# Three probability buffers, one paired value-weighting step per unit, and the projection pieces moved into the spare query slot

A Trainium2 kernel in raw Bass, reviewed for correctness before it was run.

## The reference

~~~python
import numpy as np
import jax
import jax.numpy as jnp
def _softmax(x, axis=-1):
    return jax.nn.softmax(x, axis=axis)
def _gelu(x):
    return jax.nn.gelu(x, approximate=True)
def _silu(x):
    return jax.nn.silu(x)
def _sigmoid(x):
    return jax.nn.sigmoid(x)
def _layernorm(x, axis=-1, eps=1e-05):
    m = jnp.mean(x, axis=axis, keepdims=True)
    v = jnp.var(x, axis=axis, keepdims=True)
    return (x - m) / jnp.sqrt(v + eps)
def _scatter_add(tgt, idx, src, axis=0):
    return tgt.at[idx].add(src)
def _segment_sum(src, seg, n):
    return jax.ops.segment_sum(src, seg, n)
kernel_name = 'mk_seq_postln_d1_jaxref_r4_2717a1'
def setup_inputs(seed: int=0):
    np.random.seed(seed)
    _w = jnp.asarray
    def _L0_attn_setup():
        import jax, jax.numpy as jnp
        import numpy as np
        HIDDEN = 256
        HEADS = 16
        HEAD_DIM = HIDDEN // HEADS
        ROPE_BASE = 10000.0
        def _rope_cos_sin(seq_len, dim):
            inv_freq = 1.0 / ROPE_BASE ** (jnp.arange(0, dim, 2, dtype=jnp.float32) / dim)
            t = jnp.arange(seq_len, dtype=jnp.float32)
            freqs = jnp.einsum('i,j->ij', t, inv_freq)
            emb = jnp.concatenate([freqs, freqs], axis=-1)
            return (jnp.cos(emb), jnp.sin(emb))
        def _apply_rope(x, cos, sin):
            x1, x2 = (x[..., 0::2], x[..., 1::2])
            c = cos[..., :x1.shape[-1]]
            s = sin[..., :x1.shape[-1]]
            return jnp.concatenate([x1 * c - x2 * s, x1 * s + x2 * c], axis=-1)
        key = jax.random.key(seed)
        ks = jax.random.split(key, 9)
        B, S = (4, 512)
        lim = 1.0 / np.sqrt(HIDDEN)
        def lin(kw, kb):
            W = jax.random.uniform(kw, (HIDDEN, HIDDEN), jnp.float32, -lim, lim)
            b = jax.random.uniform(kb, (HIDDEN,), jnp.float32, -lim, lim)
            return (W, b)
        Wq, bq = lin(ks[0], ks[1])
        Wk, bk = lin(ks[2], ks[3])
        Wv, bv = lin(ks[4], ks[5])
        Wo, bo = lin(ks[6], ks[7])
        x = jax.random.normal(ks[8], (B, S, HIDDEN), jnp.float32)
        return {'x': x, 'Wq': Wq, 'bq': bq, 'Wk': Wk, 'bk': bk, 'Wv': Wv, 'bv': bv, 'Wo': Wo, 'bo': bo}
    _L0_attn_in = _L0_attn_setup()
    def _L0_ffn_setup():
        import jax, jax.numpy as jnp
        import numpy as np
        EPS = 1e-05
        def _quantize(W):
            gamma = jnp.mean(jnp.abs(W))
            return jnp.clip(jnp.round(W / (gamma + EPS)), -1.0, 1.0)
        key = jax.random.key(seed)
        k_x, k_w1, k_b1, k_w2, k_b2 = jax.random.split(key, 5)
        n_embd = 256
        d_ff = 4 * n_embd
        B, S = (4, 1024)
        bound1 = 1.0 / np.sqrt(n_embd)
        bound2 = 1.0 / np.sqrt(d_ff)
        x = jax.random.normal(k_x, (B, S, n_embd), dtype=jnp.float32)
        W1 = jax.random.uniform(k_w1, (d_ff, n_embd), jnp.float32, -bound1, bound1)
        b1 = jax.random.uniform(k_b1, (d_ff,), jnp.float32, -bound1, bound1)
        W2 = jax.random.uniform(k_w2, (n_embd, d_ff), jnp.float32, -bound2, bound2)
        b2 = jax.random.uniform(k_b2, (n_embd,), jnp.float32, -bound2, bound2)
        return {'x': x, 'W1': W1, 'b1': b1, 'W2': W2, 'b2': b2}
    _L0_ffn_in = _L0_ffn_setup()
    _d = {'L0_attn_x': _L0_attn_in['x'], 'L0_attn_Wq': _L0_attn_in['Wq'], 'L0_attn_bq': _L0_attn_in['bq'], 'L0_attn_Wk': _L0_attn_in['Wk'], 'L0_attn_bk': _L0_attn_in['bk'], 'L0_attn_Wv': _L0_attn_in['Wv'], 'L0_attn_bv': _L0_attn_in['bv'], 'L0_attn_Wo': _L0_attn_in['Wo'], 'L0_attn_bo': _L0_attn_in['bo'], 'L0_ffn_W1': _L0_ffn_in['W1'], 'L0_ffn_b1': _L0_ffn_in['b1'], 'L0_ffn_W2': _L0_ffn_in['W2'], 'L0_ffn_b2': _L0_ffn_in['b2']}
    _x0 = _d['L0_attn_x']
    _d['L0_attn_x'] = jax.random.normal(jax.random.fold_in(jax.random.key(seed), 1), (16, 1024, 256), dtype=_x0.dtype)
    del _x0
    return _d
def reference(L0_attn_x, L0_attn_Wq, L0_attn_bq, L0_attn_Wk, L0_attn_bk, L0_attn_Wv, L0_attn_bv, L0_attn_Wo, L0_attn_bo, L0_ffn_W1, L0_ffn_b1, L0_ffn_W2, L0_ffn_b2):
    def _L0_attn_ref(x, Wq, bq, Wk, bk, Wv, bv, Wo, bo):
        import jax, jax.numpy as jnp
        import numpy as np
        HIDDEN = 256
        HEADS = 16
        HEAD_DIM = HIDDEN // HEADS
        ROPE_BASE = 10000.0
        def _rope_cos_sin(seq_len, dim):
            inv_freq = 1.0 / ROPE_BASE ** (jnp.arange(0, dim, 2, dtype=jnp.float32) / dim)
            t = jnp.arange(seq_len, dtype=jnp.float32)
            freqs = jnp.einsum('i,j->ij', t, inv_freq)
            emb = jnp.concatenate([freqs, freqs], axis=-1)
            return (jnp.cos(emb), jnp.sin(emb))
        def _apply_rope(x, cos, sin):
            x1, x2 = (x[..., 0::2], x[..., 1::2])
            c = cos[..., :x1.shape[-1]]
            s = sin[..., :x1.shape[-1]]
            return jnp.concatenate([x1 * c - x2 * s, x1 * s + x2 * c], axis=-1)
        B, S, _ = x.shape
        scale = HEAD_DIM ** (-0.5)
        def proj(W, b):
            y = jnp.einsum('bsd,ed->bse', x, W) + b
            return y.reshape(B, S, HEADS, HEAD_DIM).transpose(0, 2, 1, 3)
        q = proj(Wq, bq)
        k = proj(Wk, bk)
        v = proj(Wv, bv)
        cos, sin = _rope_cos_sin(S, HEAD_DIM)
        cos = cos[None, None]
        sin = sin[None, None]
        q = _apply_rope(q, cos, sin) * scale
        k = _apply_rope(k, cos, sin)
        attn = jnp.einsum('bhsd,bhtd->bhst', q, k)
        attn = jax.nn.softmax(attn, axis=-1)
        out = jnp.einsum('bhst,bhtd->bhsd', attn, v)
        out = out.transpose(0, 2, 1, 3).reshape(B, S, HIDDEN)
        return jnp.einsum('bsd,ed->bse', out, Wo) + bo
    def _L0_ffn_ref(x, W1, b1, W2, b2):
        import jax, jax.numpy as jnp
        import numpy as np
        EPS = 1e-05
        def _quantize(W):
            gamma = jnp.mean(jnp.abs(W))
            return jnp.clip(jnp.round(W / (gamma + EPS)), -1.0, 1.0)
        Wq1 = _quantize(W1)
        Wq2 = _quantize(W2)
        h = jax.nn.relu(jnp.einsum('bsd,fd->bsf', x, Wq1) + b1)
        out = jnp.einsum('bsf,df->bsd', h, Wq2) + b2
        return out
    x = L0_attn_x
    x = _layernorm(x + _L0_attn_ref(x, L0_attn_Wq, L0_attn_bq, L0_attn_Wk, L0_attn_bk, L0_attn_Wv, L0_attn_bv, L0_attn_Wo, L0_attn_bo), axis=-1)
    x = _layernorm(x + _L0_ffn_ref(x, L0_ffn_W1, L0_ffn_b1, L0_ffn_W2, L0_ffn_b2), axis=-1)
    return x
_drawn_inputs = setup_inputs
def setup_inputs(seed=0):
    import zlib
    import numpy as np
    out = dict(_drawn_inputs(seed))
    spreads = {}
    factors = {'L0_attn_Wq': 8.0,
     'L0_attn_bq': 8.0,
     'L0_attn_Wk': 8.0,
     'L0_attn_bk': 8.0,
     'L0_attn_Wv': 4.871,
     'L0_ffn_b1': 21.642,
     'L0_ffn_b2': 64.0,
     'L0_attn_bv': 4.683,
     'L0_attn_bo': 2.807}
    for name, (base, spread) in spreads.items():
        noise = np.random.default_rng([zlib.crc32(name.encode()), seed]).standard_normal(out[name].shape)
        drawn = base * np.exp(spread * noise) if base else spread * noise
        out[name] = jnp.asarray(drawn.astype(out[name].dtype))
    for name, factor in factors.items():
        out[name] = (out[name] * factor).astype(out[name].dtype)
    return out
~~~

## The kernel before

This version passed the check below.

Parts that the change does not touch are left out, as marked.

~~~python
import numpy as np
import concourse.bass as bass
from concourse import mybir
from contextlib import ExitStack
B, S, D = 16, 1024, 256
H, HD = 16, 16
F = 1024
P = 128
G = 4
HG = H // G
TQ = S // G
TL = TQ // P
TT = S // P
KC = D // P
FT = F // P
QH = 2
NQ = S // QH
STEPS = QH * TT
VW = HD + 1
PARTS = 2
TERMS = 3
ROWS = TERMS * HD
MROWS = 2
UPPER = P // 2
RING = 3
SC_BANKS = 2
MS_BANKS = 3
HALF = HG // 2
Q_PARTS = [0, 0, 1]
K_PARTS = [0, 1, 0]
EPS = 1e-5
Q_SCALE = HD ** -0.5
NS1 = HG * TT * 2
OWN_STEPS = 4
HALF_TILES = NS1 // QH
IN_WAIT = 12
TERNARY_PIECES = 4
JOBS_BEHIND = ("e0", "o0", "v0", "t3a", "f0", "f2", "g0", "g2")
PROJ_JOBS = {1: [{2: "e0", 3: "e1", 4: "o0", 5: "o1", 6: "v0", 7: "v1"}],
             2: [{0: "e0", 1: "e1", 2: "o0", 3: "o1", 4: "v0", 5: "v1"}, {8: "e0", 9: "e1", 10: "o0", 11: "o1", 12: "v0", 13: "v1"}]}
TAIL_JOBS = {0: "t3a", 1: "t3b", 6: "t4", 8: "f0", 9: "f1", 10: "f2", 11: "f3", 12: "g0", 13: "g1", 14: "g2", 15: "g3"}
SPLIT_STEP = 14
SECOND_SPLIT_STEP = 5
RECIP_AT = (10, 3)
FIRST_RECIP_AT = (11, 3)
HEADS_SIDE_BY_SIDE = (0, 2, 1, 3)
LOW_STEPS = {61: 0, 62: 1}
FIRST_NORM = {(1, 1): "sum 0", (1, 2): "sum 1", (1, 3): "stats 0", (3, 2): "stats 1", (3, 3): "moments 0"}
SECOND_SUMS = {(15, 1): "sum 0", (15, 2): "sum 1"}
LAST_PERIOD = 11
LAST_JOBS = {0: "t3a", 1: "t3b", 6: "t4", 7: "f0", 8: "f1", 9: "f2", 10: "f3", 13: "g0", 14: "g1", 15: "g2", 16: "g3"}
LAST_FIRST_NORM = {(1, 1): "sum 0", (1, 2): "sum 1", (2, 1): "stats 0", (2, 3): "stats 1", (3, 0): "moments 0"}
LAST_SECOND_NORM = {(16, 1): "sum 0", (16, 2): "sum 1", (17, 1): "stats 0", (17, 3): "stats 1", (18, 0): "moments 0"}
LAST_RECIP_AT = (3, 3)
LAST_LOW_AT = (6, 2)
SECOND_NORM = {(6, 1): "stats 0", (8, 1): "stats 1", (8, 3): "moments 0"}
NORM_BEFORE_LAST = {(0, 1): "stats 0", (0, 3): "stats 1", (2, 0): "moments 0"}
MAXIMA_AT = {(OWN_STEPS, 0): "combine 1", (OWN_STEPS, 1): "turn 1",
             (OWN_STEPS + TT, 0): "combine 0", (OWN_STEPS + TT, 1): "turn 0"}
def projected(b, g):
    if b == 0 and g < 2:
        return [(1, 2 * g), (1, 2 * g + 1)]
    batch, quarter = (b + 1, g + 2) if g < 2 else (b + 2, g - 2)
    return [] if batch >= B else [(batch, quarter)]
def projected_next(b, g):
    return projected(b + (g + 1) // G, (g + 1) % G)[:1]
def half_at(b, g, qh):
    at = QH * g + qh
    return (at % G, at // G) if b == B - 1 else (g, qh)
def last_tail(k):
    return B - 2 + k // G, k % G
def last_tails_at(step):
    return [(k, step - LAST_PERIOD * k) for k in range(G + 2) if step >= LAST_PERIOD * k]
def last_jobs(step):
    return [("tail", last_tail(k), LAST_JOBS[r]) for k, r in last_tails_at(step) if r in LAST_JOBS]
def jobs_at(b, g, step, tail):
    if b == B - 1:
        return last_jobs(g * STEPS + step)
    found = projected(b, g)
    jobs = [("tail", (b - 1, g), TAIL_JOBS[step])] if tail and step in TAIL_JOBS else []
    return jobs + [("proj", at, table[step]) for at, table in zip(found, PROJ_JOBS.get(len(found), [])) if step in table]
def behind_last_pair(jobs):
    return len(jobs) == 1 and jobs[0][2] in JOBS_BEHIND
def without_maxima(b, g, st_):
    return (b, g) == (B - 1, G - 1) and st_ >= OWN_STEPS
def head_at(b, g, st_, j):
    return HEADS_SIDE_BY_SIDE[j] if without_maxima(b, g, st_) else j
def prepared(b, g):
    return (b - (g < G - 1), (g + 1) % G)
def maximum_tiles(b, g, n, last):
    own = 4 * OWN_STEPS
    if n < own:
        if b == g == 0:
            return FIRST_TILES[n]
        return [(b, g, NS1 - own + n, NS1 - own + n)]
    if last and g == G - 1:
        return []
    return [(b + (g + 1) // G, (g + 1) % G, n - own, n - own)]
def in_first_unit():
    begin, at, parts = HALF_TILES + IN_WAIT, HALF_TILES + IN_WAIT, []
    own = 4 * OWN_STEPS
    for n in range(own):
        tiles = []
        for i in [begin + n] + ([begin + own + n % 4] if n % 4 == n // 4 else []):
            tiles.append((0, 0, at, i))
            at += 1
        parts.append(tiles)
    return parts
FIRST_TILES = in_first_unit()
FIRST_ORDER = [*range(0, HALF_TILES, 2), *range(1, HALF_TILES, 2)]
# ... lines 111 to 126 left out
def build(nc, x, xt, wqk, bqk, wv, bvc, wo, bo, w1, b1, w2, b2, rope, ident, out):
# ... lines 128 to 130 left out
    ALU = mybir.AluOpType
    ACT = mybir.ActivationFunctionType
    AX = mybir.AxisListType
    qk_d = nc.dram_tensor("qk_parts", (B, 2, D, PARTS, S), fp32).ap()
    v_d = nc.dram_tensor("v_ones", (B, G, P, TT * HG * VW), fp32).ap()
    at_d = nc.dram_tensor("attention", (B, G, P, S), fp32).ap()
    rd_d = nc.dram_tensor("reciprocals", (B, G, H, TQ), fp32).ap()
    m_d = nc.dram_tensor("maxima", (B, G, QH, MROWS, HG * S), fp32).ap()
    with ExitStack() as ctx:
        def sb(name, shape, dt=fp32):
            return ctx.enter_context(nc.sbuf_tensor(name, shape, dt))
        def pb(name, shape):
            return ctx.enter_context(nc.psum_tensor(name, shape, fp32))
        def sem(name):
            return ctx.enter_context(nc.semaphore(name))
# ... lines 146 to 150 left out
        wo_sb = sb("wo_sb", [P, KC, D])
        wo_r = [sb(f"wo_r{i}", [P, KC, D], fp32r) for i in range(2)]
        w1_sb = sb("w1_sb", [P, KC, F], fp32r)
        w2_sb = sb("w2_sb", [P, FT, D], fp32r)
        b1_sb = sb("b1_sb", [P, FT])
        bvc_sb = sb("bvc_sb", [P, KC])
        bo_sb = sb("bo_sb", [P, D])
        b2_sb = sb("b2_sb", [P, D])
        cs_sb = sb("cs_sb", [P, 2, S])
        half_sb = sb("half_sb", [P, TL])
        eps_sb = sb("eps_sb", [P, TL])
        zeros = sb("zeros", [P, HG * TT])
        asum = sb("asum", [P, 2])
        thr = sb("thr", [P, 2, 2])
        xt_sb = sb("xt_sb", [P, KC, TQ])
        xt_r = [sb(f"xt_r{i}", [P, KC, TQ], fp32r) for i in range(2)]
        ev_sb = sb("ev_sb", [P, 2, TQ])
        od_sb = sb("od_sb", [P, 2, TQ])
        os_ = sb("os_", [P, 2, TQ])
        oc = sb("oc", [P, 2, TQ])
        rot = sb("rot", [P, 2, 2, TQ])
        parts = sb("parts", [P, 2, 2, PARTS, TQ], fp32r)
        v_st = sb("v_st", [P, G, TL, HG, VW])
        qa = [sb(f"qa{i}", [P, HALF, S], fp32r) for i in range(RING + 1)]
        ka = [sb(f"ka{i}", [P, HALF, S], fp32r) for i in range(RING + 1)]
        v_sb = [sb(f"v_sb{i}", [P, TT, HG, VW]) for i in range(2)]
        prob = [sb(f"prob{i}", [P, HG, NQ]) for i in range(2)]
        at_st = [sb(f"at_st{i}", [P, NQ]) for i in range(QH)]
        mxp = [sb(f"mxp{i}", [P, 2, HG * TT]) for i in range(2)]
        mx = sb("mx", [P, HG * TT])
        mxt = sb("mxt", [P, HG * TT])
        neg = sb("neg", [P, HG * TT])
        nm = sb("nm", [P, MROWS, HG * TT], fp32r)
        ao = sb("ao", [P, KC, TQ])
        ar = sb("ar", [P, KC, TQ], fp32r)
        den = sb("den", [P, H * TQ // P])
        rden = sb("rden", [P, H * TQ // P])
        att_t = sb("att_t", [P, KC, TQ], fp32r)
        xn = sb("xn", [P, TL, D])
        xb = sb("xb", [P, TL, D])
        y = sb("y", [P, TL, D])
        st = sb("st", [P, TL, 6])
        mv = sb("mv", [P, TL, 2])
        ve = sb("ve", [P, TL])
        rstd = sb("rstd", [P, TL])
        h1 = sb("h1", [P, TL, D])
        h1b = sb("h1b", [P, TL, D])
        h1_f = sb("h1_f", [P, KC * TQ])
# ... lines 199 to 207 left out
        wv_raw = os_[:, :, :].rearrange("p i t -> p (i t)")
        sc = [pb(f"sc{i}", [P, NQ]) for i in range(SC_BANKS)]
        ms = [pb(f"ms{i}", [P, 512]) for i in range(MS_BANKS)]
        ob = pb("ob", [P, NQ])
        job = [pb(f"job{i}", [P, 512]) for i in range(2)]
        free_banks = sc + ms
# ... lines 214 to 219 left out
        first_rot = [steady_rot, [part[:, :, :] for part in hid]] * 2
        first_parts = [parts, w1_sb[:, :, :].rearrange("p i (e a t) -> p i e a t", e=2, a=PARTS),
                       w2_sb[:, :, :].rearrange("p (i n) d -> p i (n d)", i=2).rearrange("p i (e a t) -> p i e a t", e=2, a=PARTS), parts]
        raw_again = [h1b[:, :, :].rearrange("p t f -> p (t f)"), h1_f[:, :], *(part[:, :, :].rearrange("p n t -> p (n t)") for part in hid),
                     *(part[:, :, :].rearrange("p t f -> p (t f)") for part in (xn, xb, y, y2))]
# ... lines 225 to 263 left out
        QK_DMAS = 2 * 2 * TERMS
# ... lines 265 to 273 left out
        three_from = B * G * HG * STEPS - HG * (G * STEPS - min(LOW_STEPS))
        def score_bank(n):
            if n < four_from:
                return sc[n % SC_BANKS]
# ... lines 278 to 310 left out
        def rotate_odd(wait, engine, b, g):
            tt = engine.tensor_tensor
            cos, sin = table_of(g)
            wait.wait_ge(s["odd_taken"], upto(b, g, 2, 2))
            tt(os_[:, :, :], od_sb[:, :, :], sin, ALU.mult).then_inc(s["products"], 1)
            tt(oc[:, :, :], od_sb[:, :, :], cos, ALU.mult).then_inc(s["products"], 1)
        def add_products(wait, engine, b, g, into=steady_rot, out_=parts):
            tt = engine.tensor_tensor
            wait.wait_ge(s["products"], upto(b, g, 4, 4))
# ... lines 320 to 326 left out
            tt(out_[:, :, 1, 0, :], into[1], oc[:, :, :], ALU.add)
            tt(into[0], into[0], os_[:, :, :], ALU.subtract).then_inc(s["roped"], 1)
            tt(into[1], into[1], oc[:, :, :], ALU.add).then_inc(s["roped"], 1)
        def split(wait, engine, b, g):
            tt = engine.tensor_tensor
            wait.wait_ge(s["roped"], upto(b, g, 2, 2))
            tt(parts[:, :, :, 1, :], rot[:, :, :, :], parts[:, :, :, 0, :], ALU.subtract).then_inc(s["parts_done"], 1)
        def load_side(queue, i, b, g, tokens, loaded):
            ring, order = ((qa, Q_PARTS), (ka, K_PARTS))[i]
# ... lines 336 to 342 left out
        def _(sp):
# ... lines 344 to 361 left out
            def first_heads_out(g):
                sp.wait_ge(s["parts_done"], g + 1)
                first_parts_out(g, 0, P // G)
            def first_parts_out(g, begin, end):
                for i in range(2):
                    sp.dma_start(qk_d[0, i].rearrange("(p e) a t -> p e a t", e=2)[begin:end, :, :, g * TQ:(g + 1) * TQ],
                                 first_parts[g][begin:end, i].bitcast(fp32)).then_inc(first_stored[g], 16)
            def proj_out(b, g):
                v_out(b, g)
# ... lines 371 to 374 left out
            def load_qk(b, g):
                if g == 0:
                    sp.wait_ge(s["v_stored"], upto(b, G, 16, 0))
                    sp.wait_ge(s["parts_stored"], parts_stored_before(b, G))
                wait_used(sp, s["s2_ready"], upto(b, g, HG * STEPS, (1 - RING) * HG * STEPS))
                load_rows(b, g, slice(0, S), qk_loaded[slot_of(b, g)])
            def load_v(b, g, qh=0):
# ... lines 382 to 396 left out
            def store_attention(b, g, qh):
                sp.wait_ge(s["o_taken"], upto(b, g, QH, qh + 1))
                unit_, into = half_at(b, g, qh)
                sp.dma_start(at_d[b, unit_, :, into * NQ:(into + 1) * NQ], at_st[qh][:, :]).then_inc(at_stored[qh], 16)
            def tail_in(b, g):
                if (b, g) != (B - 1, G - 1):
# ... lines 403 to 433 left out
            def tail_out(b, g):
                sp.wait_ge(s["res_done"], upto(b, g, 1, 1))
                sp.dma_start(out[b, g * TQ:(g + 1) * TQ].rearrange("(t p) f -> p t f", p=P), result_of(b, g)[:, :, :]
                             ).then_inc(s["out_stored"], 16)
            def unit(b, g, tail, first, tail_before):
                proj = projected(b, g)
                if len(proj) > 1:
# ... lines 441 to 464 left out
                for at in proj[-1:]:
                    proj_out(*at)
            def batch(b, tail=True, first=False, tail_before=True):
                for g in range(G):
                    unit(b, g, tail, first, tail_before)
# ... lines 470 to 472 left out
            def more_weights():
# ... lines 474 to 476 left out
                for j in range(HG):
                    rows = (H - HG + j) * HD
                    sp.dma_start(high_wo[32 * j:32 * j + HD], wo[rows:rows + HD]).then_inc(s["more_weights"], 16)
            def heads_in_upper(first, number):
                return at_d[B - 1].rearrange("g (j c) s -> (g j) c s", c=P // HG)[first:first + number, :, upper]
            def load_low():
# ... lines 483 to 508 left out
            def last_batch():
                b = B - 1
                for st_ in range(G * STEPS):
# ... lines 512 to 532 left out
                    if st_ == 6:
                        sp.wait_ge(s["s2_ready"], upto(b, 0, HG * STEPS, 0))
                        load_rows(b, G - 1, slice(0, S), qk_loaded[slot_of(b, G - 1)])
                    for k, r in last_tails_at(st_):
# ... lines 537 to 591 left out
            load_v(0, 0)
            sp.wait_ge(s["rows_set"], 2 * RING + 2)
            load_qk(0, 1)
            move_maxima(0, 0, 0)
# ... lines 596 to 611 left out
        def _(pe):
            halves = [0]
            turned = [0]
            begun = {}
            def in_halves(banks, terms, phase, first=True, last=True, tell=None):
                if phase == 1 and first:
                    if tell:
# ... lines 619 to 743 left out
            def mid_output(phase):
                if phase == 1:
                    pe.wait_ge(s["mid_done"], 1)
                    pe.wait_ge(s["more_weights"], 96)
                    pe.wait_ge(s["exp_done"], B * G * HG * STEPS)
                    pe.wait_ge(s["o_taken"], B * G * QH)
                outs = [None, None]
# ... lines 751 to 760 left out
            def turn_denominators():
                pe.wait_ge(s["o_taken"], B * G * QH)
                pe.wait_ge(s["exp_done"], B * G * HG * STEPS)
                for c in range(NQ // P):
                    last = nc.tensor.matmul(ms[2][:, HG * c:HG * (c + 1)], at_st[1][:, c * P:(c + 1) * P],
                                            id_sb[:, :].rearrange("p (j i) -> p j i", j=HG)[:, :, HD], start=True, stop=True)
                last.then_inc(s["den_turned"], 1)
            def spread_reciprocals():
                pe.wait_ge(s["den_inverted"], 1)
                pe.wait_ge(s["exp_done"], B * G * HG * STEPS)
                for c in range(NQ // P):
                    for j in range(HG):
# ... lines 773 to 784 left out
            def late_first(g, n, phase):
                pair = first_layer_at[g, n]
                if phase == 0:
                    pe.wait_ge(s["split_low"], upto(B - 1, g, 1, 1))
                    before = [at for at in first_layer_at if at < (g, n) and first_layer_at[at] == pair]
                    if before:
                        for side in ("even", "odd"):
                            pe.wait_ge(s[f"f_{side}_taken"], upto(B - 1, before[-1][0], FT // 2, before[-1][1] + 1))
                    elif pair != "job":
                        pe.wait_ge(s["t3_taken"], upto(B - 1, n + 3, TL, 0))
# ... lines 795 to 799 left out
            def late_second(g, part, phase):
# ... lines 801 to 803 left out
                if phase == (part if g == 2 else 0):
                    pe.wait_ge(s["hid_low"], upto(B - 1, g, FT // 2, hidden[-1] // 2 + 1))
                if first and pair == "turned":
                    pe.wait_ge(s["split_low"], upto(B - 1, G, 1, 0))
                elif first:
                    for side in ("even", "odd"):
                        pe.wait_ge(s[f"f_{side}_taken"], upto(B - 1, 3, FT // 2, 2))
                terms = [[(hid_r_of[g][low][:, f, (half ^ phase) * P:((half ^ phase) + 1) * P], w2_sb[:, f, :]) for half in range(2)]
                         for f in hidden for low in range(2)]
                cross([pair], [bank[:, 0:TQ] for bank in pairs_of[pair]], terms, phase, (0, 1) if first else (), last, "t6_ready" if last else None)
            def whole(job_, *args):
                for phase in range(2):
                    free = job_(*args[:3], phase, *args[3:])
                return free
            def maximum(tiles):
                for b, g, at, n in tiles:
                    unit_, j, qt, kh = operands_of(b, g, n)
                    if at == 0 or (b == B - 1 and at == HALF_TILES):
                        pe.wait_ge(qk_loaded[slot_of(b, unit_)], loads_of(b, unit_))
                    wait_used(pe, s["s1_taken"], upto(b, g, NS1, at + 1 - MS_BANKS))
                    nc.tensor.matmul(ms[upto(b, g, NS1, at) % MS_BANKS][:, :], operand(qa, b, unit_, j, ROWS)[:, qt * P:(qt + 1) * P],
                                     operand(ka, b, unit_, j, ROWS)[:, kh * 512:(kh + 1) * 512], start=True, stop=True
                                     ).then_inc(s["s1_ready"], 1)
            def scores(b, g, st_, j, tiles):
                qh, tt = st_ // TT, st_ % TT
                n = 4 * st_ + j
                if n % (HG * TT) == 0:
                    pe.wait_ge(s["m_loaded"], upto(b, g, QH * 32, (qh + 1) * 32))
                wait_used(pe, s["exp_done"], scores_before(upto(b, g, HG * STEPS, n)))
                if without_maxima(b, g, st_) and n == HG * OWN_STEPS:
                    pe.wait_ge(s["s1_taken"], B * G * NS1)
                unit_, half = half_at(b, g, qh)
                head = head_at(b, g, st_, j)
                nc.tensor.matmul(score_bank(upto(b, g, HG * STEPS, n))[:, :], operand(ka, b, unit_, head, ROWS + MROWS)[:, tt * P:(tt + 1) * P],
                                 operand(qa, b, unit_, head, ROWS + MROWS)[:, half * NQ:(half + 1) * NQ], start=True, stop=True
                                 ).then_inc(s["s2_ready"], 1)
                maximum(tiles)
            def weigh(b, g, st_, begin=0, end=NQ):
                qh, tt = st_ // TT, st_ % TT
                values = values_of(b, g, qh)
                if st_ == 0 or (b == B - 1 and tt == 0):
                    loaded = (g if b == B - 1 else g // 2) + 1
                    pe.wait_ge(v_loaded[values], b * 32 + loaded * 16)
                    if b == 0 and g == 0:
                        pe.wait_ge(s["ob_zero"], 1)
                pe.wait_ge(s["exp_done"], upto(b, g, HG * STEPS, HG * (st_ + 1)))
                if tt == 0:
                    wait_used(pe, s["o_taken"], upto(b, g, QH, qh))
                for j in range(HG):
                    last = nc.tensor.matmul(ob[32 * j:32 * j + VW, begin:end], v_sb[values][:, tt, j, :], prob[st_ % 2][:, j, begin:end],
                                            start=(tt == 0 and begin == 0), stop=(tt == TT - 1 and end == NQ))
                if end == NQ:
                    last.then_inc(s["pv_done"], 1)
            def weigh_before(b, g, st_, first, begin, end):
                if st_ > 0:
                    weigh(b, g, st_ - 1, begin, end)
                elif not (first and g == 0):
                    weigh(b + (g - 1) // G, (g - 1) % G, STEPS - 1, begin, end)
            def run(job_, free):
                stage, at, name = job_
                if stage == "proj":
                    return proj_job(*at, name[0], int(name[1]), free)
                if name[0] == "g":
                    part = int(name[1])
                    return second_layer(*at, part // 2, range(part % 2 * FT // 2, (part % 2 + 1) * FT // 2), free)
                if name[0] == "f":
                    return first_layer(*at, int(name[1]) // 2, int(name[1]) % 2, free)
                return tail_job(*at, name, int(name == "t3b"), free)
            def batch(b, tail=True, last=False, first=False):
                free = [("bias_folded", 1), ("thr_half", 1)] + ([("ternary_done", 2 * TERNARY_PIECES)] if b else []) + ([("t6_taken", upto(b, 0, TL, -G * TL))] if tail else [])
                for g in range(G):
                    nxt = not (last and g == G - 1)
                    for st_ in range(STEPS):
                        jobs = jobs_at(b, g, st_, tail)
                        behind = behind_last_pair(jobs)
                        tiles = [maximum_tiles(b, g, 4 * st_ + n, last) for n in range(4)]
                        for j in range(HG):
                            scores(b, g, st_, j, tiles[j])
                            if j == (3 if behind else 1):
                                for job_ in jobs:
                                    free = run(job_, free)
                            if j == 3 and last and g * STEPS + st_ in LOW_STEPS:
                                low_output(2, LOW_STEPS[g * STEPS + st_])
                            if jobs and j == (1 if behind else 3):
                                weigh_before(b, g, st_, first, 0, NQ)
                            elif not jobs and j % 2 == 1:
                                weigh_before(b, g, st_, first, j // 2 * (NQ // 2), (j // 2 + 1) * (NQ // 2))
                return free
            pe.wait_ge(s["ones_set"], 1)
            pe.wait_ge(s["weights_low"], 1)
            frees = {"e": [], "o": [], "v": []}
            for g in range(G):
                for kind in ("e", "o", "v"):
                    if (g, kind) == (0, "v"):
                        pe.wait_ge(s["weights_low"], 2)
                    frees[kind] = whole(proj_job, 0, g, kind, frees[kind], first_r[g], first_banks[kind])
            for name in ("even_taken", "odd_taken", "v_taken"):
                pe.wait_ge(s[name], 2 * G)
            pe.wait_ge(s["first_rows"], 16 * QK_DMAS)
            for i, n in enumerate(FIRST_ORDER):
                if i == HALF_TILES // 2:
                    pe.wait_ge(qk_loaded[0], loads_of(0, 0))
                if i == HALF_TILES // 2 + len(free_banks):
                    pe.wait_ge(s["abs_summed"], 2)
                    nc.tensor.matmul(job[0][:, 0:2], ones[:, :], asum[:, :], start=True, stop=True).then_inc(s["sums_ready"], 1)
                    pe.wait_ge(s["consts_loaded"], 96)
                    pe.wait_ge(s["bias_spread"], KC)
                    for c in range(KC):
                        last = nc.tensor.matmul(job[1][:, 0:D], y2[:, c, 0:P], wo_sb[:, c, :], start=(c == 0), stop=(c == KC - 1))
                    last.then_inc(s["bias_ready"], 1)
                wait_used(pe, s["s1_taken"], i + 1 - len(free_banks))
                j, qt, kh = tile_of(n)
                nc.tensor.matmul(free_banks[i % len(free_banks)][:, :], operand(qa, 0, 0, j, ROWS)[:, qt * P:(qt + 1) * P],
                                 operand(ka, 0, 0, j, ROWS)[:, kh * 512:(kh + 1) * 512], start=True, stop=True
                                 ).then_inc(s["s1_ready"], 1)
            pe.wait_ge(s["s1_taken"], HALF_TILES)
            pe.wait_ge(s["rows_set"], 2 * RING)
            maximum([(0, 0, n, n) for n in range(HALF_TILES, HALF_TILES + IN_WAIT)])
            batch(0, tail=False, first=True)
            batch(1)
            for b in range(2, B - 2):
                batch(b)
            batch(B - 2)
            frees = batch(B - 1, last=True)
            end = B - 1
            weigh(end, G - 1, STEPS - 1)
            frees = run(("tail", (end, 1), "f2"), frees)
            turn_denominators()
            mid_output(1)
            spread_reciprocals()
            frees = run(("tail", (end, 1), "f3"), frees)
            high_output(2, 1)
            mid_output(0)
            high_output(2, 0, last=True)
            low_output(3, 0)
            high_output(3, 0)
            frees = run(("tail", (end, 1), "g0"), frees)
            low_output(3, 1)
            high_output(3, 1, last=True)
            frees = run(("tail", (end, 1), "g1"), frees)
            turn_norm(2)
            frees = run(("tail", (end, 1), "g2"), frees)
            frees = run(("tail", (end, 1), "g3"), frees)
            late_first(2, 0, 0)
            turn_norm(3)
# ... lines 949 to 958 left out
            late_first(3, 2, 0)
            late_first(3, 1, 1)
            late_first(3, 2, 1)
            late_second(2, 0, 0)
            late_first(3, 3, 0)
            late_second(2, 0, 1)
            late_first(3, 3, 1)
            late_second(2, 1, 1)
            late_second(3, 0, 0)
            late_second(2, 1, 0)
            late_second(3, 1, 0)
            late_second(3, 0, 1)
            late_second(3, 1, 1)
        @block.scalar
        def _(act):
            def finish(job_):
                stage, at, name = job_
                {"proj": proj_job, "tail": tail_job}[stage](*at, name)
            def exps(b, g, st_, j):
                n = 4 * st_ + j
                act.wait_ge(s["s2_ready"], upto(b, g, HG * STEPS, n + 1))
                if j == 0 and not (b == 0 and g == 0 and st_ < 2):
                    act.wait_ge(s["pv_done"], upto(b, g, STEPS, st_ - 1))
                nc.scalar.activation(prob[st_ % 2][:, head_at(b, g, st_, j), :], score_bank(upto(b, g, HG * STEPS, n))[:, :], ACT.Exp
                                     ).then_inc(s["exp_done"], 1)
            def take_outputs(b, g, qh, begin=0, end=NQ):
                if begin == 0:
                    act.wait_ge(s["pv_done"], upto(b, g, STEPS, (qh + 1) * TT))
                    wait_used(act, at_stored[qh], upto(b, g, 16, 0))
                taken = nc.scalar.activation(at_st[qh][:, begin:end], ob[:, begin:end], ACT.Copy)
                if end == NQ:
                    taken.then_inc(s["o_taken"], 1)
            def split_first(g):
                act.wait_ge(first_loaded[g], 16)
                nc.scalar.activation(first_r[g][0][:, :, :], first_x[g][:, :, :], ACT.Copy).then_inc(s["xt_high"], 1)
            def round_first(g):
                act.wait_ge(s["roped"], 2 * g + 2)
                if g == G - 1:
                    act.wait_ge(first_stored[0], 32)
                for e in range(2):
                    done = nc.scalar.activation(first_parts[g][:, :, e, 0, :], first_rot[g][e], ACT.Copy)
                done.then_inc(s["first_high"], 1)
            def split_x(b, g):
                act.wait_ge(s["xt_loaded"], upto(b, g, 16, 16) - G * 16)
                wait_used(act, s["v_ready"], upto(b, g, 1, 0))
                nc.scalar.activation(xt_r[0][:, :, :], xt_sb[:, :, :], ACT.Copy).then_inc(s["xt_high"], 1)
            def proj_job(b, g, name, tiles=(0,), banks=job):
                if name == "v1":
                    act.wait_ge(s["v_ready"], upto(b, g, 1, 1))
                    wait_used(act, s["v_stored"], upto(b, g, 16, 0))
                    for tl in tiles:
                        done = nc.scalar.activation(
                            v_st[:, :, tl, :, 0:HD],
                            banks[tl][:, TQ:TQ + D].rearrange("p (g h c) -> p g h c", g=G, h=HG), ACT.Copy)
                    done.then_inc(s["v_taken"], len(tiles))
                elif name in ("e1", "o1"):
                    eo = "eo".index(name[0])
# ... lines 1016 to 1018 left out
                    for i in tiles:
                        done = nc.scalar.activation((ev_sb, od_sb)[eo][:, i, :], banks[i][:, 0:TQ], ACT.Identity,
                                                    bias=bqk_sb[:, i, eo:eo + 1], scale=(Q_SCALE, 1.0)[i])
                    done.then_inc(s[full + "_taken"], len(tiles))
            def take_hidden(b, g, n, tile):
                act.wait_ge(s["f_ready"], upto(b, g, FT // 2, n + 1))
# ... lines 1025 to 1043 left out
                    nc.scalar.activation(half_of(high, half), banks[half].rearrange("p (k i) -> p k i", i=UPPER),
                                         ACT.Copy).then_inc(s["h1_high"], 1)
            def take_last_hidden(g, n):
                bank = pairs_of[first_layer_at[g, n]][0][:, 0:TQ]
                act.wait_ge(s["f_ready"], upto(B - 1, g, FT // 2, n + 1))
                nc.scalar.activation(hid_r_of[g][0][:, 2 * n, :], bank, ACT.Relu, bias=b1_sb[:, 2 * n:2 * n + 1])
                act.wait_ge(s["hid_low"], upto(B - 1, 2, FT // 2, n + 1 if g == G - 1 else 0))
                nc.scalar.activation(hid_of[n][:, 0, :], bank, ACT.Relu, bias=b1_sb[:, 2 * n:2 * n + 1]
                                     ).then_inc(s["f_even_taken"], 1)
            def finish_rest(job_):
                stage, at, name = job_
                if name in ("f1", "f3"):
                    take_hidden(*at, int(name[1]), job[0][:, TQ:2 * TQ])
            def batch(b, tail=True, first=False):
                for g in range(G):
                    for st_ in range(STEPS):
                        taken = []
                        if st_ == TT + 1:
                            take_outputs(b, g, 0)
                        if st_ == 1 and not (first and g == 0):
                            taken = [(b + (g - 1) // G, (g - 1) % G, 1)]
                        in_pieces = jobs_at(b, g, 1, tail) and not behind_last_pair(jobs_at(b, g, 1, tail))
                        for at in taken:
                            take_outputs(*at, 0, NQ // 2 if in_pieces else NQ)
                        exps(b, g, st_, 0)
                        exps(b, g, st_, 1)
                        if in_pieces:
                            for at in taken:
                                take_outputs(*at, NQ // 2)
                        for job_ in jobs_at(b, g, st_, tail):
                            finish(job_)
                        if st_ == SPLIT_STEP:
                            for at in projected_next(b, g):
                                split_x(*at)
                        exps(b, g, st_, 2)
                        exps(b, g, st_, 3)
                        for job_ in jobs_at(b, g, st_, tail):
                            finish_rest(job_)
                        if st_ == SECOND_SPLIT_STEP:
                            for at in projected(b, g)[1:]:
                                split_x(*at)
            split_first(0)
            act.wait_ge(s["weights_loaded"], 48)
# ... lines 1087 to 1095 left out
            for g in range(G):
                for name in ("e1", "o1", "v1"):
                    proj_job(0, g, name, (0, 1), first_banks[name[0]])
                    if name == "o1":
# ... lines 1100 to 1103 left out
                        if g == G - 1:
                            for at in range(2):
                                act.wait_ge(first_stored[at], 32)
                            load_side(act, 0, 0, 0, slice(0, NQ), s["first_rows"])
            round_first(G - 1)
            for n in range(2):
                act.wait_ge(s[("w1_loaded", "w2_loaded")[n]], 16)
                wait_used(act, s["abs_summed"], n)
                nc.scalar.activation(scratch, prob[n][:, :, :].rearrange("p h q -> p (h q)"),
                                     ACT.Abs, accum_out=asum[:, n:n + 1]).then_inc(s["abs_summed"], 1)
            for at in range(2, G):
# ... lines 1115 to 1133 left out
        def _(dve):
# ... lines 1135 to 1260 left out
            def take_turned_low(b, g, banks, parts_):
                first = 2 * upto(b - (B - 2), g, 1, 0)
                for half in range(2):
                    dve.wait_ge(s["h1_high"], first + half + 1)
                    last = nc.vector.tensor_tensor(half_of(parts_[1], half), banks[half].rearrange("p (k i) -> p k i", i=UPPER),
                                                   half_of(parts_[0], half), ALU.subtract)
# ... lines 1267 to 1340 left out
            nc.vector.memset(mx[:, :], 0.0).then_inc(s["mx_cleared"], 1)
            def first_maxima(begin, end):
                for i in range(begin, end):
                    j, qt, kh = tile_of(FIRST_ORDER[i])
                    dve.wait_ge(s["s1_ready"], i + 1)
                    nc.vector.reduce_max(mxp[0][:, kh, j * TT + qt:j * TT + qt + 1], free_banks[i % len(free_banks)][:, :], AX.X).then_inc(s["s1_taken"], 1)
            nc.vector.memset(ob[:, :], 0.0).then_inc(s["ob_zero"], 1)
            nc.vector.memset(v_st[:, :, :, :, :].rearrange("p g t h c -> p (g t h c)"), 1.0)
            nc.vector.memset(ones[:, :], 1.0).then_inc(s["ones_set"], 1)
# ... lines 1350 to 1394 left out
            dve.wait_ge(s["den_turned"], 1)
            nc.vector.reciprocal(high_rden, ms[2][:, 0:HG * NQ // P]).then_inc(s["den_inverted"], 1)
            dve.wait_ge(s["spread_done"], 1)
            dve.wait_ge(s["o_taken"], B * G * QH)
# ... lines 1399 to 1686 left out
def rope_table():
# ... lines 1688 to 1693 left out
    return np.ascontiguousarray(np.tile(table, (H, 1, 1, 1)).astype(np.float32))
def kernel(**inputs):
# ... lines 1696 to 1721 left out
    args = [nc.dram_tensor(n, v.shape, mybir.dt.from_np(v.dtype), kind="ExternalInput").ap() for n, v in arrays.items()]
    args.append(nc.dram_tensor("out", (B, S, D), mybir.dt.float32, kind="ExternalOutput").ap())
# ... lines 1724 to 1727 left out
~~~

## The change

The change lets the tensor engine skip the value weighting at step 11 of each unit before the last batch, and run the weightings of steps 10 and 11 back to back at step 12. To hold the extra step, the probabilities rotate over three buffers, indexed by a global step number, and the exponentials wait only for the step that last used the same buffer. The third buffer is paid for by placing `parts` in `qa[RING]`, the query slot beyond the three-slot ring. The last batch keeps its old one-step schedule.

~~~diff
--- before.py
+++ after.py
@@ -31,8 +31,10 @@
 EPS = 1e-5
 Q_SCALE = HD ** -0.5
 NS1 = HG * TT * 2
 OWN_STEPS = 4
+PROBS = 3
+JOINED = (12,)
 HALF_TILES = NS1 // QH
 IN_WAIT = 12
 TERNARY_PIECES = 4
 JOBS_BEHIND = ("e0", "o0", "v0", "t3a", "f0", "f2", "g0", "g2")
@@ -78,10 +80,20 @@
         return last_jobs(g * STEPS + step)
     found = projected(b, g)
     jobs = [("tail", (b - 1, g), TAIL_JOBS[step])] if tail and step in TAIL_JOBS else []
     return jobs + [("proj", at, table[step]) for at, table in zip(found, PROJ_JOBS.get(len(found), [])) if step in table]
-def behind_last_pair(jobs):
-    return len(jobs) == 1 and jobs[0][2] in JOBS_BEHIND
+def joined(b, st_):
+    return b < B - 1 and st_ in JOINED
+def behind_last_pair(b, st_, jobs):
+    return joined(b, st_) or joined(b, st_ + 1) and len(jobs) == 0 or len(jobs) == 1 and jobs[0][2] in JOBS_BEHIND
+def step_number(b, g, st_):
+    return (b * G + g) * STEPS + st_
+def weighed_at(b, g, st_):
+    now = step_number(b, g, st_)
+    if now == 0 or joined(b, st_ + 1):
+        return []
+    before = now - (2 if joined(b, st_) else 1)
+    return [(n // (G * STEPS), n // STEPS % G, n % STEPS) for n in range(before, now)]
 def without_maxima(b, g, st_):
     return (b, g) == (B - 1, G - 1) and st_ >= OWN_STEPS
 def head_at(b, g, st_, j):
     return HEADS_SIDE_BY_SIDE[j] if without_maxima(b, g, st_) else j
@@ -168,14 +180,14 @@
         od_sb = sb("od_sb", [P, 2, TQ])
         os_ = sb("os_", [P, 2, TQ])
         oc = sb("oc", [P, 2, TQ])
         rot = sb("rot", [P, 2, 2, TQ])
-        parts = sb("parts", [P, 2, 2, PARTS, TQ], fp32r)
         v_st = sb("v_st", [P, G, TL, HG, VW])
         qa = [sb(f"qa{i}", [P, HALF, S], fp32r) for i in range(RING + 1)]
         ka = [sb(f"ka{i}", [P, HALF, S], fp32r) for i in range(RING + 1)]
         v_sb = [sb(f"v_sb{i}", [P, TT, HG, VW]) for i in range(2)]
-        prob = [sb(f"prob{i}", [P, HG, NQ]) for i in range(2)]
+        parts = qa[RING][:, :, :].rearrange("p h t -> p (h t)").rearrange("p (i e a t) -> p i e a t", i=2, e=2, a=PARTS)
+        prob = [sb(f"prob{i}", [P, HG, NQ]) for i in range(PROBS)]
         at_st = [sb(f"at_st{i}", [P, NQ]) for i in range(QH)]
         mxp = [sb(f"mxp{i}", [P, 2, HG * TT]) for i in range(2)]
         mx = sb("mx", [P, HG * TT])
         mxt = sb("mxt", [P, HG * TT])
@@ -849,17 +861,13 @@
                 pe.wait_ge(s["exp_done"], upto(b, g, HG * STEPS, HG * (st_ + 1)))
                 if tt == 0:
                     wait_used(pe, s["o_taken"], upto(b, g, QH, qh))
                 for j in range(HG):
-                    last = nc.tensor.matmul(ob[32 * j:32 * j + VW, begin:end], v_sb[values][:, tt, j, :], prob[st_ % 2][:, j, begin:end],
+                    last = nc.tensor.matmul(ob[32 * j:32 * j + VW, begin:end], v_sb[values][:, tt, j, :],
+                                            prob[step_number(b, g, st_) % PROBS][:, j, begin:end],
                                             start=(tt == 0 and begin == 0), stop=(tt == TT - 1 and end == NQ))
                 if end == NQ:
                     last.then_inc(s["pv_done"], 1)
-            def weigh_before(b, g, st_, first, begin, end):
-                if st_ > 0:
-                    weigh(b, g, st_ - 1, begin, end)
-                elif not (first and g == 0):
-                    weigh(b + (g - 1) // G, (g - 1) % G, STEPS - 1, begin, end)
             def run(job_, free):
                 stage, at, name = job_
                 if stage == "proj":
                     return proj_job(*at, name[0], int(name[1]), free)
@@ -874,21 +882,24 @@
                 for g in range(G):
                     nxt = not (last and g == G - 1)
                     for st_ in range(STEPS):
                         jobs = jobs_at(b, g, st_, tail)
-                        behind = behind_last_pair(jobs)
+                        behind = behind_last_pair(b, st_, jobs)
+                        due = weighed_at(b, g, st_)
                         tiles = [maximum_tiles(b, g, 4 * st_ + n, last) for n in range(4)]
                         for j in range(HG):
                             scores(b, g, st_, j, tiles[j])
                             if j == (3 if behind else 1):
                                 for job_ in jobs:
                                     free = run(job_, free)
                             if j == 3 and last and g * STEPS + st_ in LOW_STEPS:
                                 low_output(2, LOW_STEPS[g * STEPS + st_])
-                            if jobs and j == (1 if behind else 3):
-                                weigh_before(b, g, st_, first, 0, NQ)
-                            elif not jobs and j % 2 == 1:
-                                weigh_before(b, g, st_, first, j // 2 * (NQ // 2), (j // 2 + 1) * (NQ // 2))
+                            if (jobs or len(due) != 1) and j == (1 if behind else 3):
+                                for at in due:
+                                    weigh(*at)
+                            elif not jobs and len(due) == 1 and j % 2 == 1:
+                                for at in due:
+                                    weigh(*at, j // 2 * (NQ // 2), (j // 2 + 1) * (NQ // 2))
                 return free
             pe.wait_ge(s["ones_set"], 1)
             pe.wait_ge(s["weights_low"], 1)
             frees = {"e": [], "o": [], "v": []}
@@ -976,11 +987,11 @@
                 {"proj": proj_job, "tail": tail_job}[stage](*at, name)
             def exps(b, g, st_, j):
                 n = 4 * st_ + j
                 act.wait_ge(s["s2_ready"], upto(b, g, HG * STEPS, n + 1))
-                if j == 0 and not (b == 0 and g == 0 and st_ < 2):
-                    act.wait_ge(s["pv_done"], upto(b, g, STEPS, st_ - 1))
-                nc.scalar.activation(prob[st_ % 2][:, head_at(b, g, st_, j), :], score_bank(upto(b, g, HG * STEPS, n))[:, :], ACT.Exp
+                if j == 0:
+                    wait_used(act, s["pv_done"], step_number(b, g, st_) + 1 - PROBS)
+                nc.scalar.activation(prob[step_number(b, g, st_) % PROBS][:, head_at(b, g, st_, j), :], score_bank(upto(b, g, HG * STEPS, n))[:, :], ACT.Exp
                                      ).then_inc(s["exp_done"], 1)
             def take_outputs(b, g, qh, begin=0, end=NQ):
                 if begin == 0:
                     act.wait_ge(s["pv_done"], upto(b, g, STEPS, (qh + 1) * TT))
@@ -1061,9 +1072,9 @@
                         if st_ == TT + 1:
                             take_outputs(b, g, 0)
                         if st_ == 1 and not (first and g == 0):
                             taken = [(b + (g - 1) // G, (g - 1) % G, 1)]
-                        in_pieces = jobs_at(b, g, 1, tail) and not behind_last_pair(jobs_at(b, g, 1, tail))
+                        in_pieces = jobs_at(b, g, 1, tail) and not behind_last_pair(b, 1, jobs_at(b, g, 1, tail))
                         for at in taken:
                             take_outputs(*at, 0, NQ // 2 if in_pieces else NQ)
                         exps(b, g, st_, 0)
                         exps(b, g, st_, 1)
~~~

## The check

The check is the build for the chip, then a run in the instruction-level simulator with its race detector on. The run must end, and the outputs must be finite and agree with the reference within bounds. The ways it can end:

A. it passes
B. a data race: two accesses to the same memory (SBUF, PSUM or DRAM) that nothing orders, a PSUM bank conflict among them
C. a semaphore race: a wait that different increments can meet, or an increment or clear that is not ordered with a wait and can change what the wait sees
D. deadlock or hang: instructions wait on each other for ever, whether the build finds the cycle, the simulator stops, or the run times out
E. NaN or inf turns up in an output or on the way
F. wrong values: finite, but they differ from the reference by more than the check allows
G. a read of memory that was never written or still holds another tile's data, or an access out of bounds
H. the build refuses the kernel: no space, an operand or instruction that the hardware rules do not allow, or a check of the builder such as low-precision accumulation
I. the chip stops the program with an error

## The review, before the run

**Probability ring.** ACT writes `prob[step_number % 3]` and PE reads the same index in `weigh`.
- Step n overwrites the data of step n-3. `wait_used(act, s["pv_done"], step_number(b, g, st_) + 1 - PROBS)` waits for n-2 completions, so steps 0 to n-3 are finished.
- The global number carries the rotation over unit borders. 16 is not a multiple of 3, so a local step number would have failed there; both sides use the global one.
- The read side still waits for `exp_done` at `HG * (st_ + 1)`.

**Count of weightings.** `weighed_at` gives `[]` at step 11, steps 10 and 11 at step 12, and one step elsewhere.
- Step 0 of a unit takes step 15 of the unit before; global step 0 takes nothing.
- For b = 15, `joined` is false and every step takes its predecessor. The closing `weigh(end, G - 1, STEPS - 1)` handles step 1023.
- That is 1024 increments of `pv_done`, in order, from PE alone.
- With an empty or two-entry `due`, the first branch runs whole widths once, so there is no double weighting.

**Deadlock at the pair.**
- ACT at step 12 needs `pv_done` ≥ 10 within the unit. Step 9 was weighed at step 10, so this is met.
- PE at step 12 issues scores 0 and 1, which need the exponentials of step 11 heads 2 and 3. The waits for 44 and 48 exponentials inside the two `weigh` calls are then already met.
- ACT at step 13 needs 11, and step 12 supplies step 10 before its scores 2 and 3. No cycle appears.
- Jobs at step 12 are `g0`, `v0` or none. Running them after score 3 needs only exponentials 0 and 1, which ACT issues before `finish(job_)`.
- At step 11, `f3` or `o1` still runs after score 1, as before.

**Bank `ob`.** Start and stop depend on `tt`, `begin` and `end`. Steps 10 and 11 are `tt` 2 and 3, in the middle of a group. The takes at steps 9 and 1 fall away from the pair and keep their `pv_done` and `o_taken` waits. `in_pieces` asks about step 1, where `joined` is false for both 1 and 2.

**Relaxed ACT wait.** Scores issue after earlier weightings in PE order, so `s2_ready` still orders almost everything the old wait did. Only the prob buffers needed the rest, and three of them cover it.

**`parts` in `qa[RING]`.**
- Size: 2·2·2·256 = 2048 fp32r elements, exactly HALF·S. The net SBUF change is -8 KiB + 8 KiB. The view is an AP like the `w1_sb` and `w2_sb` entries of `first_parts`, so slicing and `bitcast` have precedent.
- Lifetime: `load_qk` waits on `s2_ready` for a ring of three, so slot 3 should serve only the last batch. The last projection is (15, 3), at b = 14, g = 1. A full-token load of batch 15 needs all its pieces in DRAM, and `load_qk` at g = 0 waits for `parts_stored_before(b, G)`. By the Trainium skill ("DMA: Bandwidth & Descriptors"), the full completion count means the transfer has finished. The store's read of `parts` therefore precedes the overwrite.
- Constant rows: `parts` covers all 128 partitions and would erase anything preset in `qa[RING]`. The scores put keys on the stationary side and queries on the moving side, and the maximum belongs to a query. So `qa` takes the reloaded maxima and `ka` the constant rows. Eight `rows_set` increments fit two partition halves of four `ka` slots.

**Startup.** Raw weights use `prob[0]` and `prob[1]` before any exponential; `prob[2]` is written before it is read. `first_parts` keeps its `first_stored` wait before reuse.

**Least trust.** The omitted alias definitions deserve it: a startup `scratch`, or a last-batch view such as `high_wo`, placed in `parts` or `qa[RING]` would now collide. A closing-phase alias of `prob[0]` that assumed step 1023 uses buffer 1 would too, since 1023 mod 3 is 0. The visible closing code waits for all of `o_taken`, which covers the final weighting. Nothing visible makes such an overlap.

Chances: A 0.71, B 0.11, C 0.01, D 0.04, E 0.01, F 0.06, G 0.02, H 0.03, I 0.01.

Forecast: A

## The result

The version passed the check. It also gave the right result on a Trainium2 chip.

## Why

No run with a part left out is shown. Before and after both passed, so the account below comes from the visible code, and the slips named are not run.

**Probability ring.** ACT writes and PE reads `prob[step_number(b, g, st_) % PROBS]`.
- Step n reuses the buffer of step n-3. ACT first does `wait_used(act, s["pv_done"], step_number(b, g, st_) + 1 - PROBS)`, which asks for n-2 completions, so steps 0 to n-3 are weighed.
- PE order gives the same cover a second time. Score 0 of step n is issued after `weigh` of step n-3 in every case, because the pair at 12 handles step 10 before the scores of 13. The wait on `s2_ready` therefore stands behind that weighing too.
- The slip that would break it is a local `st_ % PROBS` on both sides. Sixteen is not a multiple of three, so step 15 and global step 16 would both take buffer 0. ACT at step 16 waits for 14 completions only. PE weighs step 15 after scores 0 and 1 of step 16, so the exponentials could overwrite data still to be read.

**Each step weighed once.** `weighed_at` returns nothing at step 11, steps 10 and 11 at step 12, and the predecessor elsewhere; global step 0 has none.
- The last batch is excluded by `b < B - 1`. `weigh(end, G - 1, STEPS - 1)` closes it, which makes 1024 increments of `pv_done`, all from PE and in order.
- The test `joined(b, st_ + 1)` looks only inside a unit. A pair placed at step 0 would go wrong: step 15 would still weigh step 14, and step 0 would weigh 14 and 15.

**No cycle at the pair.** In PE order, step 12 runs scores 0 and 1, then `weigh` of 10 and 11, then scores 2 and 3, then any job.
- The weighings wait for exponentials of steps 10 and 11. ACT issues these before its step 12.
- ACT at step 12 needs 10 completions in the unit, and step 9 was weighed at PE's step 10. ACT at step 13 needs 11, which the pair supplies.
- `finish(job_)` on ACT follows exponentials 0 and 1, which are what PE's scores 2 and 3 need.

**Bank `ob`.** Steps 10 and 11 are `tt` 2 and 3, so neither starts nor stops a group. The gate `wait_used(pe, s["o_taken"], ...)` at `tt == 0` falls at other steps.

**`parts` in `qa[RING]`.**
- The view holds 2·2·2·256 = 2048 elements per partition, exactly HALF·S. The 8 KiB it saves pays for the third `prob`.
- The last piece is (15, 3), projected at b = 14, g = 1. In the last batch the visible load of unit G - 1 by SP is at `st_ == 6`, after a wait for every score before that batch.
- `load_qk` at g = 0 also waits for `parts_stored_before(b, G)`, and the stored pieces are what the loads read back. The store's read of `parts` is thus over before the slot is filled.
- Placing `parts` in a slot of the three-slot ring would have let loads and pieces overwrite each other.

**Not settled.** `slot_of`, `parts_stored_before`, `scores_before`, the writer counted by `rows_set`, and any further views of `prob` or `qa` at startup or in the closing phase are in omitted lines. That the constant rows lie in `ka` and not in `qa[RING]` is inferred from `scores`. The pass agrees with these readings but does not prove each one. Whether the change saves time is not shown.

## On a chip

The chip run reported above gave the right result; nothing shown answers the question of speed.

## The review in hindsight

The review was right. The deciding step was to trace both engines around the pair with numbers: "ACT at step 12 needs `pv_done` ≥ 10 within the unit. Step 9 was weighed at step 10, so this is met." Together with the count of 1024 weightings and the remark that a local step number would fail at unit borders, this answered the ring and the deadlock question as far as the visible lines go.

The alias was argued from size, from the last projection at b = 14, g = 1, and from the wait for the stored pieces. Its constant-row argument was an inference from operand sides and a count of eight, and the review listed the omitted views as its least trusted place.

One argument stopped short. It says `s2_ready` "still orders almost everything the old wait did". PE order shows more: score 0 of step n always follows the weighing of step n-3, so the ring is covered twice.

## What to carry to other kernels

When a ring grows or a consumer is delayed, write out for one slot which step wrote it, which instruction reads it last, and what count the next writer waits for. Carry the index across unit borders, since a ring length that does not divide the unit length needs a global number on both sides, or a wait that allows for the slot repeated at the border. When one buffer is laid over another, compare the sizes, find the last use of the first tenant and the first write of the second, and name the wait between them. When work is moved to another trip, count that every item is still done once, the borders and the last trip included.
